# A change to a kernel

A Trainium2 kernel in raw Bass. Each change is traced through the code before it is run; then its result is given, and at the end why.

## The inputs

The reference program's inputs, by name, type and shape:

~~~text
x: float32 [16, 64, 64, 64]
L0_conv_wq: float32 [64, 64, 1, 1]
L0_conv_q_gamma: float32 [64]
L0_conv_q_beta: float32 [64]
L0_conv_q_mean: float32 [64]
L0_conv_q_var: float32 [64]
L0_conv_wk: float32 [64, 64, 3, 3]
L0_conv_k_gamma: float32 [64]
L0_conv_k_beta: float32 [64]
L0_conv_k_mean: float32 [64]
L0_conv_k_var: float32 [64]
L0_conv_wv: float32 [64, 64, 1, 1]
L0_conv_v_gamma: float32 [64]
L0_conv_v_beta: float32 [64]
L0_conv_v_mean: float32 [64]
L0_conv_v_var: float32 [64]
L0_conv_pos_h: float32 [64, 3, 1]
L0_conv_pos_w: float32 [64, 1, 3]
L0_conv_o_gamma: float32 [64]
L0_conv_o_beta: float32 [64]
L0_conv_o_mean: float32 [64]
L0_conv_o_var: float32 [64]
L1_conv_Wg: float32 [32, 64]
L1_conv_bg: float32 [32]
L1_conv_Wt: float32 [32, 64]
L1_conv_bt: float32 [32]
L1_conv_Wp: float32 [32, 64]
L1_conv_bp: float32 [32]
L1_conv_Ww: float32 [64, 32]
L1_conv_bw: float32 [64]
~~~

## The kernel

This version passes the check below. Parts that the changes do not touch are left out, as marked.

~~~python
from contextlib import ExitStack
import numpy as np
import concourse.bass as bass
from concourse import mybir
F32 = mybir.dt.float32
F16 = mybir.dt.float16
F32R = mybir.dt.float32r
ALU = mybir.AluOpType
ACT = mybir.ActivationFunctionType
AX_X = mybir.AxisListType.X
B, C, H, W = 16, 64, 64, 64
HW = H * W
K = 3
TAPS = K * K
HEADS = C // 8
CPH = C // HEADS
CI = 32
EPS = 1e-5
P = 128
PAIRS = B // 2
HP, WP = H + 2, W + 2
CH = 512
CHUNKS = HW // CH
CR = CH // W
QT = 1024
QUARTERS = HW // QT
QR = QT // W
GP = QT // 8
SPLIT = 4096.0
AV_RING = 9
MT = HW // P
STEPS = MT // 2
def layer0_attention(nc, x, consts, x1):
    with ExitStack() as ctx:
        def sb(name, shape, dt=F32):
            return ctx.enter_context(nc.sbuf_tensor(name, shape, dt))
        def sem(name):
            return ctx.enter_context(nc.semaphore(name))
# ... lines 39 to 56 left out
        spare = sb("spare", [P, 8])
# ... lines 58 to 70 left out
        acc = sb("acc", [P, 2, CH])
        xo = sb("xo", [P, 2, CH])
        ps = ctx.enter_context(nc.psum_tensor("psa", [P, 8, CH], F32))
        SPREAD, CONV = 3, 5
        const_in = sem("const_in")
        zeroed = sem("zeroed")
        bn_step = sem("bn_step")
# ... lines 78 to 81 left out
        conv_free = sem("conv_free")
        prod_ready = sem("prod_ready")
        prod_free = sem("prod_free")
# ... lines 85 to 93 left out
        av_ready = sem("av_ready")
        av_free = sem("av_free")
# ... lines 96 to 102 left out
        def steps(eng, step):
            with eng.Fori(0, PAIRS // 2 - 1) as d:
                for par in range(2):
                    with eng.Fori(0, QUARTERS) as u:
                        step(d * 2 + par, par, u, True)
            for par in range(2):
                with eng.Fori(0, QUARTERS) as u:
                    step(PAIRS - 2 + par, par, u, par == 0)
        @block.sync
        def _(sp):
            def load(hf, pair, c):
                for half, row in ((slice(0, C), 0), (slice(C, P), 1)):
                    sp.dma_start(xw[half, hf:hf + 1], x_pairs[:, bass.ds(pair, 1), :, bass.ds(c * CR + row, CR + 1), :])\
                        .then_inc(x_in[hf], 16)
            def load_next(n, pair, u, wrap):
                for hf in range(2):
                    sp.wait_ge(conv_done, 3 * (n + hf + 1))
                    if wrap:
                        load(hf, pair + 1, hf)
                    else:
                        load(hf, pair, 2 * u + 2 + hf)
            for dst, name in loads:
                sp.dma_start(dst[:], consts[name]).then_inc(const_in, 16)
            for hf in range(2):
                load(hf, 0, hf)
            with sp.Fori(0, QUARTERS - 1) as u:
                load_next(2 * u, 0, u, False)
            load_next(CHUNKS - 2, 0, 0, True)
            def step(pair, u, wrap, conv):
                g = pair * QUARTERS + u
                if conv:
                    load_next(CHUNKS + 2 * g, pair + 1, u, wrap)
                for hf in range(2):
                    sp.wait_ge(xo_ready, 2 + 2 * g + hf + 1)
                    sp.dma_start(x1_rows[:, bass.ds(pair, 1), bass.ds((u * 2 + hf) * CH, CH)],
                                 xo[:, hf:hf + 1, :]).then_inc(xo_free[hf], 16)
            with sp.Fori(0, PAIRS - 2) as pair:
                with sp.Fori(0, QUARTERS - 1) as u:
                    step(pair, u, False, True)
                step(pair, QUARTERS - 1, True, True)
            with sp.Fori(0, QUARTERS - 1) as u:
                step(PAIRS - 2, u, False, True)
            step(PAIRS - 2, QUARTERS - 1, False, False)
            with sp.Fori(0, QUARTERS) as u:
                step(PAIRS - 1, u, False, False)
            for hf in range(2):
                sp.wait_ge(xo_free[hf], 16 + 16 * B * CHUNKS // 4)
        @block.vector
        def _(dve):
# ... lines 152 to 178 left out
            def over_taps(a, h):
                return a[:, halves[h]].rearrange("p (o n) -> p o n", o=1).broadcast_to([P, TAPS, GP // 2])
            def step(pair, par, u, conv):
# ... lines 182 to 200 left out
                for h in range(2):
                    dve.wait_ge(exp_ready, 2 * g + h + 1)
                    nc.vector.tensor_reduce(lsum[:, halves[h]], attn[:, :, halves[h]].rearrange(
                        "p t n -> p n t"), AX_X, ALU.add).then_inc(sum_ready, 1)
                for h in range(2):
                    dve.wait_ge(sum_ready, 2 * g + h + 1)
# ... lines 207 to 216 left out
                for hf in range(2):
                    for t in range(TAPS):
                        dy, dx = t // K, t % K
                        a = (g * 2 + hf) * TAPS + t
                        dve.wait_ge(spread_done, a + 1)
                        dve.wait_ge(av_free, a + 1)
                        nc.vector.tensor_tensor(
                            av[:, (hf * TAPS + t) % AV_RING, :].rearrange("p (a b) -> p a b", b=W),
                            ps[:, SPREAD + (hf + t) % 2, :].rearrange("p (a b) -> p a b", b=W),
                            vp[:, par, bass.ds(u * QR + hf * CR + dy, CR), dx:dx + W],
                            ALU.mult).then_inc(av_ready, 1)
            steps(dve, step)
        @block.scalar
        def _(act):
            def evacuate(n, j, par, c):
                dst = [q[:, par, bass.ds(c * CH, CH)].rearrange("p (a b) -> p a b", b=W),
                       kp[:, par, bass.ds(c * CR + 1, CR), 1:W + 1],
                       vp[:, par, bass.ds(c * CR + 1, CR), 1:W + 1]][j]
                act.wait_ge(conv_done, 3 * n + j + 1)
                nc.scalar.activation(dst, ps[:, CONV + j, :].rearrange("p (a b) -> p a b", b=W),
                                     [ACT.Relu, ACT.Relu, ACT.Identity][j], bias=shift[:, j:j + 1],
                                     scale=inv[:, j:j + 1]).then_inc(conv_free, 1)
            act.wait_ge(bn_step, 1)
            nc.scalar.activation(root[:], veps[:], ACT.Sqrt).then_inc(root_ready, 1)
            act.wait_ge(bn_step, 8)
            act.wait_ge(zeroed, 2)
            nc.scalar.activation(root[:], mi[:], ACT.Exp).then_inc(root_ready, 1)
            with act.Fori(0, QUARTERS) as u:
                for hf in range(2):
                    for j in range(3):
                        evacuate(2 * u + hf, j, 0, 2 * u + hf)
            halves = [slice(h * GP // 2, (h + 1) * GP // 2) for h in range(2)]
            def step(pair, par, u, conv):
                g = pair * QUARTERS + u
                def next_pair(hf, js):
                    if conv:
                        for j in js:
                            evacuate(CHUNKS + 2 * g + hf, j, 1 - par, 2 * u + hf)
                act.wait_ge(av_ready, 2 + TAPS * CHUNKS * pair)
                next_pair(0, [0])
                for h in range(2):
                    act.wait_ge(sub_ready, 2 * g + h + 1)
                    nc.scalar.activation(attn[:, :, halves[h]], lsub[:, :, halves[h]],
                                         ACT.Exp).then_inc(exp_ready, 1)
                next_pair(0, [1, 2])
                for h in range(2):
                    act.wait_ge(attn_ready, 2 * g + h + 1)
                    nc.scalar.activation(attn_hi[:, :, halves[h]], attn[:, :, halves[h]], ACT.Copy,
                                         scale=SPLIT).then_inc(hi_ready, 1)
                next_pair(1, [0, 1, 2])
                for hf in range(2):
                    n = g * 2 + hf
                    act.wait_ge(av_free, AV_RING + TAPS * (n + 1))
                    act.wait_ge(xo_free[hf], 16 * (g + 1))
                    nc.scalar.activation(xo[:, hf, :], acc[:, hf, :], ACT.Relu, bias=shift[:, 3:4],
                                         scale=inv[:, 3:4]).then_inc(xo_ready, 1)
            steps(act, step)
        @block.gpsimd
        def _(pool):
            for i, (s, n) in enumerate([(conv_free, 3), (prod_free, 3), (av_ready, 2), (av_free, AV_RING),
                                        (xo_free[0], 16), (xo_free[1], 16), (xo_ready, 2)]):
                nc.gpsimd.memset(spare[:, i:i + 1], 0.0).then_inc(s, n)
            with pool.Fori(0, B * CHUNKS // 4) as g:
                for hf in range(2):
                    n = g * 2 + hf
                    for t in range(1, TAPS):
                        pool.wait_ge(av_ready, 2 + TAPS * n + t + 1)
                        if t == 1:
                            pool.wait_ge(xo_ready, n + 1)
                            first = av[:, (hf * TAPS) % AV_RING, :]
                        else:
                            pool.wait_ge(av_free, AV_RING + TAPS * n + t)
                            first = acc[:, hf, :]
                        nc.gpsimd.tensor_tensor(acc[:, hf, :], first, av[:, (hf * TAPS + t) % AV_RING, :],
                                                ALU.add).then_inc(av_free, 2 if t == 1 else 1)
        @block.tensor
        def _(pe):
            PIECES = [(0, 0)] + [(1, s) for s in range(2 * K)] + [(2, 0)]
            def pieces(m, hf, which):
                for piece in which:
                    j, s = PIECES[piece]
                    if piece == 0:
                        pe.wait_ge(x_in[hf], 32 * (m + 1))
                    if s == 0:
                        pe.wait_ge(conv_free, 3 * (2 * m + hf) + j + 1)
                    row, col = (s // K, s % K) if j == 1 else (1, 1)
                    w = [wq[:], wk[:, s, :], wv[:]][j]
                    last = j != 1 or s == 2 * K - 1
                    for i in range(2):
                        mm = nc.tensor.matmul(ps[C * i:C * i + C, CONV + j, :].rearrange("p (a b) -> p a b", b=W),
                                              w, xw[:, hf, i, row:row + CR, col:col + W],
                                              start=(s == 0), stop=last)
                    if last:
                        mm.then_inc(conv_done, 1)
            pe.wait_ge(const_in, 16 * len(loads))
            pe.wait_ge(sel_ready, 1)
            with pe.Fori(0, QUARTERS) as u:
                for hf in range(2):
                    pieces(u, hf, range(8))
            def step(pair, par, u, conv):
                g = pair * QUARTERS + u
                todo = [(hf, piece) for hf in range(2) for piece in range(8)] if conv else []
                def fill(n):
                    for _ in range(min(n, len(todo))):
                        hf, piece = todo.pop(0)
                        pieces(QUARTERS + g, hf, [piece])
                for t in range(TAPS):
                    pe.wait_ge(prod_ready, TAPS * g + t + 1)
                    for s in range(2):
                        for j in range(4):
                            mm = nc.tensor.matmul(
                                ps[32 * j:32 * j + 32, t // 4, (t % 4) * GP:(t % 4 + 1) * GP],
                                headsum[:, s, :], prod[:, t % 3, (2 * j + s) * GP:(2 * j + s + 1) * GP],
                                start=(s == 0), stop=(s == 1))
                    mm.then_inc(prod_free, 1)
                    if t in (0, 1, 3, 4, 6, 7):
                        fill(1)
                fill(8)
                pe.wait_ge(lo_ready, 2 * (g + 1))
                for hf in range(2):
                    for t in range(TAPS):
                        a = (g * 2 + hf) * TAPS + t
                        pe.wait_ge(av_ready, a + 1)
                        for i in range(4):
                            out = ps[:, SPREAD + (hf + t) % 2, i * GP:(i + 1) * GP]
                            grp = 4 * hf + i
                            nc.tensor.matmul(out, sel[:, grp, :], attn_hi[:, t, :], start=True, stop=False)
                            mm = nc.tensor.matmul(out, sel[:, grp, :], attn_lo[:, t, :], start=False, stop=True)
                        mm.then_inc(spread_done, 1)
                        if hf == 0 and t in (2, 6):
                            fill(1)
            steps(pe, step)
def layer1_attention(nc, x1, consts, out):
    with ExitStack() as ctx:
        def sb(name, shape, dt=F32):
            return ctx.enter_context(nc.sbuf_tensor(name, shape, dt))
        def sem(name):
            return ctx.enter_context(nc.semaphore(name))
        KR = 3 * CI
        w_theta = sb("w_theta", [P, 2, P])
        w_phi = sb("w_phi", [P, 2, P])
        w_out = sb("w_out", [P, 2, P])
        ident = sb("ident", [P, P])
        bias = sb("bias", [P, 2])
        bw = sb("bw", [P, 1])
        spare = sb("spare1", [P, 8])
        xb = sb("xb", [P, 2, HW])
        th = sb("th", [P, 2, HW], F32R)
        ph = sb("ph", [P, 2, HW], F32R)
        th_stage = sb("th_stage", [P, CH], F32R)
        gs = sb("gs", [P, HW])
        gt = sb("gt", [P, 2, MT, 2 * CI])
        prob = sb("prob", [P, 4, 2 * CH])
        tmax = sb("tmax", [P, 4, CHUNKS])
        nmax = sb("nmax", [P, 4])
        ysb = sb("ysb", [P, CH])
# ... lines 373 to 375 left out
        ps = ctx.enter_context(nc.psum_tensor("psb", [P, 8, CH], F32))
        YB, MISC = 6, 7
        const_in = sem("const1_in")
        set_up = sem("set_up")
        gt_zeroed = sem("gt_zeroed")
        xb_in = [sem("xb_in0"), sem("xb_in1")]
        theta_mm = sem("theta_mm")
        phi_mm = sem("phi_mm")
        theta_hi = sem("theta_hi")
        phi_hi = sem("phi_hi")
        theta_lo = sem("theta_lo")
        phi_lo = sem("phi_lo")
# ... lines 388 to 394 left out
        score_mm = sem("score_mm")
        exp_done = sem("exp_done")
        pv_done = sem("pv_done")
        y_ready = sem("y_ready")
        out_mm = sem("out_mm")
        rz_ready = sem("rz_ready")
        yn_ready = sem("yn_ready")
# ... lines 402 to 405 left out
                 (bias, "bias"), (bw, "bw")]
        QUADS = B // 4
        block = ctx.enter_context(nc.Block())
        MAX_SLOTS = [0] * STEPS
        for s in range(14):
            MAX_SLOTS[s] = 3 if s in (1, 8, 11, 12) else 2
        SLOT0 = [sum(MAX_SLOTS[:s]) for s in range(STEPS)]
        assert sum(MAX_SLOTS) == 32
        def images(eng, body, peeled=1):
            with eng.Fori(0, QUADS) as quad:
                for j in range(4):
                    b = quad * 4 + j
                    body(j, 0, b, quad)
                    with eng.Fori(1, CHUNKS - peeled) as c:
                        body(j, c, b, quad)
                    for c in range(CHUNKS - peeled, CHUNKS):
                        body(j, c, b, quad)
        def is_last(c):
            return isinstance(c, int) and c == CHUNKS - 1
        def is_first(c):
            return isinstance(c, int) and c == 0
        @block.sync
        def _(sp):
            for dst, name in loads:
                sp.dma_start(dst[:], consts[name]).then_inc(const_in, 16)
            def load(slot, pair):
                sp.dma_start(xb[:, slot:slot + 1, :], xb_rows[:, bass.ds(pair, 1), :]).then_inc(xb_in[slot], 16)
            def quad_stores(quad, last):
                for j in range(4):
                    with sp.Fori(0, CHUNKS) as c:
                        b = quad * 4 + j
                        r = C * (j % 2)
                        sp.wait_ge(o_ready, b * CHUNKS + c + 1)
                        sp.dma_start(out[bass.ds(b, 1), :, bass.ds(c * CH, CH)].rearrange("b c n -> c b n"),
                                     osb[r:r + C, :].rearrange("p (o n) -> p o n", o=1)).then_inc(o_stored, 16)
                    if j == 1:
                        load(0, 0 if last else quad * 2 + 2)
                    if j == 3 and not last:
                        load(1, quad * 2 + 3)
            load(0, 0)
            load(1, 1)
            with sp.Fori(0, QUADS - 1) as quad:
                quad_stores(quad, False)
            quad_stores(QUADS - 1, True)
            sp.wait_ge(o_stored, 16 + 16 * B * CHUNKS)
            sp.wait_ge(xb_in[0], 16 * (QUADS + 1))
        @block.gpsimd
        def _(pool):
            nc.gpsimd.memset(gt[:], 0.0).then_inc(gt_zeroed, 1)
            pool.wait_ge(gt_zeroed, 1)
            nc.gpsimd.memset(gt[:, :, :, CI:CI + 1], 1.0).then_inc(set_up, 1)
            nc.gpsimd.memset(spare[:, 0:1], 0.0).then_inc(max_free, 4)
            nc.gpsimd.memset(spare[:, 1:2], 0.0).then_inc(exp_done, 2)
            nc.gpsimd.memset(spare[:, 2:3], 0.0).then_inc(pv_done, 4)
            nc.gpsimd.memset(spare[:, 3:4], 0.0).then_inc(phi_lo, 1)
            nc.gpsimd.memset(spare[:, 4:5], 0.0).then_inc(y_ready, 1)
            nc.gpsimd.memset(spare[:, 5:6], 0.0).then_inc(yn_ready, 1)
            nc.gpsimd.memset(spare[:, 6:7], 0.0).then_inc(out_mm, 1)
            nc.gpsimd.memset(spare[:, 7:8], 0.0).then_inc(o_stored, 16)
        def pe_theta(n, j, c):
            return nc.tensor.matmul(ps[0:KR, MISC, :], w_theta[:, j % 2, 0:KR],
                                    xb[:, (j // 2) % 2, bass.ds(c * CH, CH)],
                                    start=True, stop=True).then_inc(theta_mm, 1)
        def pe_phi(n, j, c):
            return nc.tensor.matmul(ps[:, MISC, :], w_phi[:, j % 2, :],
                                    xb[:, (j // 2) % 2, bass.ds(c * CH, CH)],
                                    start=True, stop=True).then_inc(phi_mm, 1)
        @block.tensor
        def _(pe):
            def max_slot(k, m, buf, projected=None):
                if k == 0:
                    pe.wait_ge(staged, m + 1)
                if projected is not None and k == 28:
                    pe.wait_ge(phi_lo, projected)
                pe.wait_ge(max_free, 32 * m + k + 1)
                nc.tensor.matmul(ps[:, 2 + k % 4, :], th_stage[0:KR, (k % 4) * P:(k % 4 + 1) * P],
                                 ph[0:KR, buf, (k // 4) * CH:(k // 4 + 1) * CH],
                                 start=True, stop=True).then_inc(max_mm, 1)
            def max_row(m):
                pe.wait_ge(nmax_ready, m + 1)
                for i in range(4):
                    mm = nc.tensor.matmul(ps[KR:KR + 1, MISC, i * P:(i + 1) * P], nmax[:, i:i + 1],
                                          ident[:], start=True, stop=True)
                mm.then_inc(row_mm, 1)
            pe.wait_ge(const_in, 16 * len(loads))
            pe.wait_ge(xb_in[0], 16)
            pe.wait_ge(set_up, 2)
            with pe.Fori(0, CHUNKS) as c:
                pe.wait_ge(phi_lo, 1 + c)
                pe_theta(c, 0, c)
                pe.wait_ge(theta_lo, c + 1)
                pe_phi(c, 0, c)
            pe.wait_ge(phi_lo, 1 + CHUNKS)
            pe.wait_ge(phi_hi, 2 * CHUNKS)
            for k in range(32):
                max_slot(k, 0, 0)
            max_row(0)
            def body(j, c, b, quad):
                g = b * CHUNKS + c
                cur, nxt = j % 2, (j + 1) % 2
                jn = (j + 1) % 4
                mbuf = nxt if is_last(c) else cur
                projected = 1 + CHUNKS * (b + 2) if is_last(c) else None
                def weighted_sum(s):
                    pe.wait_ge(exp_done, 2 + MT * g + 2 * s + 2)
                    if s == 0:
                        pe.wait_ge(gt_ready, b + 1)
                        pe.wait_ge(y_ready, 1 + g)
                    for h in range(2):
                        mm = nc.tensor.matmul(ps[C * h:C * h + C, YB, :], gt[:, cur, 2 * s + h, :],
                                              prob[:, s % 4, h * CH:(h + 1) * CH],
                                              start=(s == 0), stop=(s == STEPS - 1))
                    mm.then_inc(pv_done, 1)
                def output(done):
                    pe.wait_ge(row_ready, done + 1)
                    pe.wait_ge(y_ready, 1 + done)
                    nc.tensor.matmul(ps[:, MISC, :], w_out[:, cur, :], ysb[:], start=True,
                                     stop=True).then_inc(out_mm, 1)
                pe.wait_ge(row_ready, g + 1)
                for s in range(STEPS):
                    slots = [SLOT0[s] + i for i in range(MAX_SLOTS[s])]
                    for k in slots[:1]:
                        max_slot(k, g + 1, mbuf, projected)
                    for h in range(2):
                        mt = 2 * s + h
                        pe.wait_ge(exp_done, MT * g + mt + 1)
                        nc.tensor.matmul(ps[:, h, :], ph[0:KR + 1, cur, mt * P:(mt + 1) * P],
                                              th[0:KR + 1, cur, bass.ds(c * CH, CH)], start=True,
                                         stop=True).then_inc(score_mm, 1)
                    if s == 1 and not is_first(c):
                        output(g)
                    if s == 7:
                        pe.wait_ge(yn_ready, 1 + g)
                        if jn == 2:
                            pe.wait_ge(xb_in[1], 16 * (quad + 1))
                        if jn == 0:
                            pe.wait_ge(xb_in[0], 16 * (quad + 2))
                        pe_theta(g, jn, c)
                    if s == 10:
                        pe.wait_ge(theta_lo, CHUNKS + g + 1)
                        pe_phi(g, jn, c)
                    for k in slots[1:2]:
                        max_slot(k, g + 1, mbuf, projected)
                    if s >= 1:
                        weighted_sum(s - 1)
                    if s == STEPS - 1:
                        pe.wait_ge(phi_hi, 2 * (CHUNKS + g + 1))
                        pe.wait_ge(phi_lo, 1 + CHUNKS + g + 1)
                        max_row(g + 1)
                    for k in slots[2:]:
                        max_slot(k, g + 1, mbuf, projected)
                weighted_sum(STEPS - 1)
                if is_last(c):
                    output(g + 1)
            images(pe, body)
        @block.scalar
        def _(act):
            def theta_upper(n, buf, c):
                act.wait_ge(theta_mm, n + 1)
                nc.scalar.activation(th[0:KR, buf, bass.ds(c * CH, CH)], ps[0:KR, MISC, :], ACT.Identity,
                                     bias=bias[0:KR, 0:1]).then_inc(theta_hi, 1)
            def phi_upper(n, buf, c, b):
                act.wait_ge(phi_mm, n + 1)
                nc.scalar.activation(ph[0:KR, buf, bass.ds(c * CH, CH)], ps[0:KR, MISC, :], ACT.Identity,
                                     bias=bias[0:KR, 1:2]).then_inc(phi_hi, 1)
                if b is not None:
                    act.wait_ge(gt_ready, b + 1)
                nc.scalar.activation(gs[KR:P, bass.ds(c * CH, CH)], ps[KR:P, MISC, :], ACT.Identity,
                                     bias=bias[KR:P, 1:2]).then_inc(phi_hi, 1)
            def row_of_maxima(m, buf, c):
                act.wait_ge(row_mm, m + 1)
                nc.scalar.activation(th[KR:KR + 1, buf, bass.ds(c * CH, CH)], ps[KR:KR + 1, MISC, :],
                                     ACT.Copy).then_inc(row_ready, 1)
            act.wait_ge(const_in, 16 * len(loads))
            with act.Fori(0, CHUNKS) as c:
                theta_upper(c, 0, c)
                phi_upper(c, 0, c, None)
            row_of_maxima(0, 0, 0)
            def body(j, c, b, quad):
                g = b * CHUNKS + c
                cur, nxt = j % 2, (j + 1) % 2
                for s in range(STEPS):
                    act.wait_ge(pv_done, STEPS * g + s + 1)
                    for h in range(2):
                        act.wait_ge(score_mm, MT * g + 2 * s + h + 1)
                        nc.scalar.activation(prob[:, s % 4, h * CH:(h + 1) * CH], ps[:, h, :],
                                             ACT.Exp).then_inc(exp_done, 1)
                    if s == 8:
                        theta_upper(CHUNKS + g, nxt, c)
                    if s == 11:
                        phi_upper(CHUNKS + g, nxt, c, b)
                    if s == STEPS - 1:
                        if is_last(c):
                            row_of_maxima(g + 1, nxt, 0)
                        else:
                            row_of_maxima(g + 1, cur, c + 1)
                act.wait_ge(pv_done, 4 + STEPS * (g + 1))
                act.wait_ge(out_mm, 1 + g)
                nc.scalar.copy(ysb[:], ps[:, YB, :]).then_inc(y_ready, 1)
            images(act, body)
        @block.vector
        def _(dve):
            def theta_lower(n, buf, c):
                part = th[2 * CI:KR, buf, bass.ds(c * CH, CH)]
                dve.wait_ge(theta_hi, n + 1)
                nc.vector.scalar_tensor_tensor(out=part, in0=ps[2 * CI:KR, MISC, :], scalar=bias[2 * CI:KR, 0:1],
                                               in1=part.bitcast(F32), op0=ALU.add,
                                               op1=ALU.subtract).then_inc(theta_lo, 1)
            def phi_lower(n, buf, c):
                part = ph[CI:2 * CI, buf, bass.ds(c * CH, CH)]
                dve.wait_ge(phi_hi, 2 * (n + 1))
                nc.vector.scalar_tensor_tensor(out=part, in0=ps[CI:2 * CI, MISC, :], scalar=bias[CI:2 * CI, 1:2],
                                               in1=part.bitcast(F32), op0=ALU.add,
                                               op1=ALU.subtract).then_inc(phi_lo, 1)
            def transpose_g(b, buf):
                dve.wait_ge(phi_hi, 2 * CHUNKS * (b + 1))
                for k in range(4):
                    src = gs[KR:P, :].rearrange("p (t k i) -> p t k i", k=4, i=CI)[:, :, k, :]
                    ins = nc.vector.transpose(gt[CI * k:CI * k + CI, buf, :, 0:CI], src)
                ins.then_inc(gt_ready, 1)
            def stage(have, buf, c):
                dve.wait_ge(theta_lo, have)
                nc.vector.tensor_scalar(th_stage[0:KR, :], th[0:KR, buf, bass.ds(c * CH, CH)].bitcast(F32),
                                        1.0, None, ALU.mult).then_inc(staged, 1)
            def reduce_slot(k, m):
                dve.wait_ge(max_mm, 32 * m + k + 1)
                nc.vector.tensor_reduce(tmax[:, k % 4, k // 4:k // 4 + 1], ps[:, 2 + k % 4, :], AX_X,
                                        ALU.max).then_inc(max_free, 1)
            def negated_maxima(m, first=False):
                dve.wait_ge(max_free, 4 + 32 * (m + 1))
                if not first:
                    dve.wait_ge(row_mm, m)
                nc.vector.tensor_reduce(nmax[:], tmax[:], AX_X, ALU.max, negate=True).then_inc(nmax_ready, 1)
            nc.vector.memset(ph[KR:KR + 1, :, :].bitcast(F32), 1.0).then_inc(set_up, 1)
            dve.wait_ge(const_in, 16 * len(loads))
            dve.wait_ge(set_up, 2)
            with dve.Fori(0, CHUNKS) as c:
                theta_lower(c, 0, c)
                phi_lower(c, 0, c)
            transpose_g(0, 0)
            stage(1, 0, 0)
            for k in range(32):
# ... lines 648 to 650 left out
            def body(j, c, b, quad):
# ... lines 652 to 654 left out
                z = C - r
                def reciprocals(done, part):
                    dve.wait_ge(out_mm, 1 + done)
                    cols = slice(part * P, (part + 1) * P)
                    nc.vector.reciprocal(rz[r:r + C, cols], ps[z:z + C, MISC, cols]).then_inc(rz_ready, 1)
                def normalized(done):
                    dve.wait_ge(rz_ready, 4 * done)
                    nc.vector.tensor_tensor(yn[r:r + C, :], ps[r:r + C, MISC, :], rz[r:r + C, :],
                                            ALU.mult).then_inc(yn_ready, 1)
                def finished(done, oc):
                    dve.wait_ge(yn_ready, 1 + done)
                    dve.wait_ge(o_stored, 16 * done)
                    nc.vector.scalar_tensor_tensor(out=osb[r:r + C, :], in0=yn[r:r + C, :],
                                                   scalar=bw[r:r + C, :],
                                                   in1=xb[r:r + C, j // 2, bass.ds(oc * CH, CH)],
                                                   op0=ALU.add, op1=ALU.add).then_inc(o_ready, 1)
                for s in range(STEPS):
                    for k in range(SLOT0[s], SLOT0[s] + MAX_SLOTS[s]):
                        reduce_slot(k, g + 1)
                    if not is_first(c):
                        if 2 <= s <= 5:
                            reciprocals(g, s - 2)
                        if s == 5:
                            normalized(g)
                        if s == 6:
                            finished(g, c - 1)
                    if s == 8:
                        theta_lower(CHUNKS + g, nxt, c)
                    if s == 11:
                        phi_lower(CHUNKS + g, nxt, c)
                negated_maxima(g + 1)
                if isinstance(c, int) and c >= CHUNKS - 2:
# ... lines 687 to 696 left out
def conv_attention_kernel(nc, x, consts, out):
    x1 = nc.dram_tensor("x1_scratch", [B, C, HW], F32, kind="Internal").ap()
    layer0_attention(nc, x, consts, x1)
    layer1_attention(nc, x1, consts, out)
def lay_out(a):
# ... lines 702 to 728 left out
    for i in range(2):
        rows = slice(C * i, C * i + C)
        for r in range(3):
            z["w_theta"][rows, i, CI * r:CI * r + CI] = a["L1_conv_Wt"].T
            z["w_phi"][rows, i, CI * r:CI * r + CI] = a["L1_conv_Wp"].T
        z["w_phi"][rows, i, 3 * CI:] = a["L1_conv_Wg"].T
        for h in range(2):
            z["w_out"][C * h:C * h + CI, i, rows] = a["L1_conv_Ww"].T
            z["w_out"][C * h + CI, i, C - C * i:2 * C - C * i] = 1
    z["ident"] = np.eye(P, dtype=f)
    none = np.zeros(CI, f)
    z["bias"] = np.stack([np.concatenate([a["L1_conv_bt"]] * 3 + [none]),
# ... lines 741 to 743 left out
def kernel(**inputs):
# ... lines 745 to 752 left out
    aps = {name: nc.dram_tensor(f"in_{name}", v.shape, mybir.dt.from_np(v.dtype), kind="ExternalInput").ap()
           for name, v in arrays.items()}
    out = nc.dram_tensor("out_0_dram", (B, C, HW), F32, kind="ExternalOutput").ap()
# ... lines 756 to 759 left out
~~~

## The check

Each version is built for the chip and then run in the instruction-level simulator with its race detector on. The run must end, and the outputs must be finite and agree with the reference within bounds. A version can fail by a data race, a semaphore race, a deadlock, NaN or inf, wrong values, a read of memory that it has not written, or a refusal by the build. The simulator fills memory that was never written with NaN and refuses most reads of bytes that still belong to an earlier tile.

## Change 1, to the kernel above

~~~diff
--- before.py
+++ after.py
@@ -29,7 +29,10 @@
 SPLIT = 4096.0
 AV_RING = 9
 MT = HW // P
-STEPS = MT // 2
+STEPS = -(-MT // 3)
+SUMS = STEPS - 1
+ZRING = SUMS // 2
+PRING = MT // 2
 def layer0_attention(nc, x, consts, x1):
     with ExitStack() as ctx:
         def sb(name, shape, dt=F32):
@@ -71,7 +74,7 @@
         acc = sb("acc", [P, 2, CH])
         xo = sb("xo", [P, 2, CH])
         ps = ctx.enter_context(nc.psum_tensor("psa", [P, 8, CH], F32))
-        SPREAD, CONV = 3, 5
+        SPREAD, CONV = 2, 5
         const_in = sem("const_in")
         zeroed = sem("zeroed")
         bn_step = sem("bn_step")
@@ -222,7 +225,7 @@
                         dve.wait_ge(av_free, a + 1)
                         nc.vector.tensor_tensor(
                             av[:, (hf * TAPS + t) % AV_RING, :].rearrange("p (a b) -> p a b", b=W),
-                            ps[:, SPREAD + (hf + t) % 2, :].rearrange("p (a b) -> p a b", b=W),
+                            ps[:, SPREAD + t % 3, :].rearrange("p (a b) -> p a b", b=W),
                             vp[:, par, bass.ds(u * QR + hf * CR + dy, CR), dx:dx + W],
                             ALU.mult).then_inc(av_ready, 1)
             steps(dve, step)
@@ -252,7 +255,7 @@
                     if conv:
                         for j in js:
                             evacuate(CHUNKS + 2 * g + hf, j, 1 - par, 2 * u + hf)
-                act.wait_ge(av_ready, 2 + TAPS * CHUNKS * pair)
+                act.wait_ge(av_ready, 3 + TAPS * CHUNKS * pair)
                 next_pair(0, [0])
                 for h in range(2):
                     act.wait_ge(sub_ready, 2 * g + h + 1)
@@ -273,14 +276,14 @@
             steps(act, step)
         @block.gpsimd
         def _(pool):
-            for i, (s, n) in enumerate([(conv_free, 3), (prod_free, 3), (av_ready, 2), (av_free, AV_RING),
+            for i, (s, n) in enumerate([(conv_free, 3), (prod_free, 3), (av_ready, 3), (av_free, AV_RING),
                                         (xo_free[0], 16), (xo_free[1], 16), (xo_ready, 2)]):
                 nc.gpsimd.memset(spare[:, i:i + 1], 0.0).then_inc(s, n)
             with pool.Fori(0, B * CHUNKS // 4) as g:
                 for hf in range(2):
                     n = g * 2 + hf
                     for t in range(1, TAPS):
-                        pool.wait_ge(av_ready, 2 + TAPS * n + t + 1)
+                        pool.wait_ge(av_ready, 3 + TAPS * n + t + 1)
                         if t == 1:
                             pool.wait_ge(xo_ready, n + 1)
                             first = av[:, (hf * TAPS) % AV_RING, :]
@@ -338,7 +341,7 @@
                         a = (g * 2 + hf) * TAPS + t
                         pe.wait_ge(av_ready, a + 1)
                         for i in range(4):
-                            out = ps[:, SPREAD + (hf + t) % 2, i * GP:(i + 1) * GP]
+                            out = ps[:, SPREAD + t % 3, i * GP:(i + 1) * GP]
                             grp = 4 * hf + i
                             nc.tensor.matmul(out, sel[:, grp, :], attn_hi[:, t, :], start=True, stop=False)
                             mm = nc.tensor.matmul(out, sel[:, grp, :], attn_lo[:, t, :], start=False, stop=True)
@@ -359,14 +362,16 @@
         ident = sb("ident", [P, P])
         bias = sb("bias", [P, 2])
         bw = sb("bw", [P, 1])
-        spare = sb("spare1", [P, 8])
+        spare = sb("spare1", [P, 9])
         xb = sb("xb", [P, 2, HW])
         th = sb("th", [P, 2, HW], F32R)
         ph = sb("ph", [P, 2, HW], F32R)
         th_stage = sb("th_stage", [P, CH], F32R)
         gs = sb("gs", [P, HW])
-        gt = sb("gt", [P, 2, MT, 2 * CI])
-        prob = sb("prob", [P, 4, 2 * CH])
+        gt = sb("gt", [P, 2, MT, CI])
+        ones = sb("ones", [P, CI])
+        prob = sb("prob", [P, PRING, CH])
+        psum3 = sb("psum3", [P, ZRING, CH])
         tmax = sb("tmax", [P, 4, CHUNKS])
         nmax = sb("nmax", [P, 4])
         ysb = sb("ysb", [P, CH])
@@ -377,7 +382,7 @@
         YB, MISC = 6, 7
         const_in = sem("const1_in")
         set_up = sem("set_up")
-        gt_zeroed = sem("gt_zeroed")
+        ones_zeroed = sem("ones_zeroed")
         xb_in = [sem("xb_in0"), sem("xb_in1")]
         theta_mm = sem("theta_mm")
         phi_mm = sem("phi_mm")
@@ -395,6 +400,8 @@
         score_mm = sem("score_mm")
         exp_done = sem("exp_done")
         pv_done = sem("pv_done")
+        pair_added = sem("pair_added")
+        z_ready = sem("z_ready")
         y_ready = sem("y_ready")
         out_mm = sem("out_mm")
         rz_ready = sem("rz_ready")
@@ -406,9 +413,7 @@
                  (bias, "bias"), (bw, "bw")]
         QUADS = B // 4
         block = ctx.enter_context(nc.Block())
-        MAX_SLOTS = [0] * STEPS
-        for s in range(14):
-            MAX_SLOTS[s] = 3 if s in (1, 8, 11, 12) else 2
+        MAX_SLOTS = [3] * (STEPS - 3) + [4, 4, 0]
         SLOT0 = [sum(MAX_SLOTS[:s]) for s in range(STEPS)]
         assert sum(MAX_SLOTS) == 32
         def images(eng, body, peeled=1):
@@ -451,23 +456,43 @@
             sp.wait_ge(xb_in[0], 16 * (QUADS + 1))
         @block.gpsimd
         def _(pool):
-            nc.gpsimd.memset(gt[:], 0.0).then_inc(gt_zeroed, 1)
-            pool.wait_ge(gt_zeroed, 1)
-            nc.gpsimd.memset(gt[:, :, :, CI:CI + 1], 1.0).then_inc(set_up, 1)
+            nc.gpsimd.memset(ones[:], 0.0).then_inc(ones_zeroed, 1)
+            pool.wait_ge(ones_zeroed, 1)
+            nc.gpsimd.memset(ones[:, 0:1], 1.0).then_inc(set_up, 1)
+            pool.wait_ge(set_up, 1)
+            nc.gpsimd.memset(ph[KR:KR + 1, 1, :].bitcast(F32), 1.0).then_inc(set_up, 1)
+            pool.wait_ge(set_up, 3)
             nc.gpsimd.memset(spare[:, 0:1], 0.0).then_inc(max_free, 4)
             nc.gpsimd.memset(spare[:, 1:2], 0.0).then_inc(exp_done, 2)
-            nc.gpsimd.memset(spare[:, 2:3], 0.0).then_inc(pv_done, 4)
-            nc.gpsimd.memset(spare[:, 3:4], 0.0).then_inc(phi_lo, 1)
+            nc.gpsimd.memset(spare[:, 2:3], 0.0).then_inc(pv_done, STEPS)
+            nc.gpsimd.memset(spare[:, 8:9], 0.0).then_inc(z_ready, SUMS)
+            nc.gpsimd.memset(spare[:, 3:4], 0.0).then_inc(phi_lo, 2)
             nc.gpsimd.memset(spare[:, 4:5], 0.0).then_inc(y_ready, 1)
             nc.gpsimd.memset(spare[:, 5:6], 0.0).then_inc(yn_ready, 1)
             nc.gpsimd.memset(spare[:, 6:7], 0.0).then_inc(out_mm, 1)
             nc.gpsimd.memset(spare[:, 7:8], 0.0).then_inc(o_stored, 16)
-        def pe_theta(n, j, c):
-            return nc.tensor.matmul(ps[0:KR, MISC, :], w_theta[:, j % 2, 0:KR],
+            def step(g, t):
+                n = t // 3
+                dst = psum3[:, n % ZRING, :]
+                if n >= ZRING:
+                    pool.wait_ge(pv_done, STEPS + STEPS * g + (n - ZRING + 1) + 1)
+                else:
+                    pool.wait_ge(pv_done, STEPS * g + (n + SUMS - ZRING + 1) + 1)
+                pool.wait_ge(exp_done, 2 + MT * g + t + 2)
+                nc.gpsimd.tensor_tensor(dst, prob[:, t % PRING, :], prob[:, (t + 1) % PRING, :],
+                                        ALU.add).then_inc(pair_added, 1)
+                pool.wait_ge(exp_done, 2 + MT * g + t + 3)
+                pool.wait_ge(pair_added, SUMS * g + n + 1)
+                nc.gpsimd.tensor_tensor(dst, dst, prob[:, (t + 2) % PRING, :], ALU.add).then_inc(z_ready, 1)
+            with pool.Fori(0, B * CHUNKS) as g:
+                for n in range(SUMS):
+                    step(g, 3 * n)
+        def pe_theta(n, j, c, bank=MISC):
+            return nc.tensor.matmul(ps[0:KR, bank, :], w_theta[:, j % 2, 0:KR],
                                     xb[:, (j // 2) % 2, bass.ds(c * CH, CH)],
                                     start=True, stop=True).then_inc(theta_mm, 1)
-        def pe_phi(n, j, c):
-            return nc.tensor.matmul(ps[:, MISC, :], w_phi[:, j % 2, :],
+        def pe_phi(n, j, c, bank=MISC):
+            return nc.tensor.matmul(ps[:, bank, :], w_phi[:, j % 2, :],
                                     xb[:, (j // 2) % 2, bass.ds(c * CH, CH)],
                                     start=True, stop=True).then_inc(phi_mm, 1)
         @block.tensor
@@ -489,13 +514,14 @@
                 mm.then_inc(row_mm, 1)
             pe.wait_ge(const_in, 16 * len(loads))
             pe.wait_ge(xb_in[0], 16)
-            pe.wait_ge(set_up, 2)
-            with pe.Fori(0, CHUNKS) as c:
-                pe.wait_ge(phi_lo, 1 + c)
-                pe_theta(c, 0, c)
-                pe.wait_ge(theta_lo, c + 1)
-                pe_phi(c, 0, c)
-            pe.wait_ge(phi_lo, 1 + CHUNKS)
+            pe.wait_ge(set_up, 3)
+            with pe.Fori(0, CHUNKS // 2) as cc:
+                for par in range(2):
+                    c = 2 * cc + par
+                    pe.wait_ge(phi_lo, 1 + c)
+                    pe_theta(c, 0, c, 2 * par)
+                    pe_phi(c, 0, c, 2 * par + 1)
+            pe.wait_ge(phi_lo, 2 + CHUNKS)
             pe.wait_ge(phi_hi, 2 * CHUNKS)
             for k in range(32):
                 max_slot(k, 0, 0)
@@ -505,16 +531,25 @@
                 cur, nxt = j % 2, (j + 1) % 2
                 jn = (j + 1) % 4
                 mbuf = nxt if is_last(c) else cur
-                projected = 1 + CHUNKS * (b + 2) if is_last(c) else None
+                projected = 2 + CHUNKS * (b + 2) if is_last(c) else None
                 def weighted_sum(s):
-                    pe.wait_ge(exp_done, 2 + MT * g + 2 * s + 2)
+                    tiles = range(3 * s, min(3 * s + 3, MT))
+                    pe.wait_ge(exp_done, 2 + MT * g + tiles[-1] + 1)
                     if s == 0:
                         pe.wait_ge(gt_ready, b + 1)
                         pe.wait_ge(y_ready, 1 + g)
-                    for h in range(2):
-                        mm = nc.tensor.matmul(ps[C * h:C * h + C, YB, :], gt[:, cur, 2 * s + h, :],
-                                              prob[:, s % 4, h * CH:(h + 1) * CH],
-                                              start=(s == 0), stop=(s == STEPS - 1))
+                    for t in tiles:
+                        mm = nc.tensor.matmul(ps[CI * (t % 3):CI * (t % 3) + CI, YB, :], gt[:, cur, t, :],
+                                              prob[:, t % PRING, :], start=(t < 3), stop=(t >= MT - 3))
+                    zs = []
+                    if s >= 1:
+                        pe.wait_ge(z_ready, SUMS + SUMS * g + s)
+                        zs.append(psum3[:, (s - 1) % ZRING, :])
+                    if s == STEPS - 1:
+                        zs += [prob[:, t % PRING, :] for t in tiles]
+                    for i, z in enumerate(zs):
+                        mm = nc.tensor.matmul(ps[KR:P, YB, :], ones[:], z, start=(s == 1),
+                                              stop=(s == STEPS - 1 and i == len(zs) - 1))
                     mm.then_inc(pv_done, 1)
                 def output(done):
                     pe.wait_ge(row_ready, done + 1)
@@ -524,97 +559,98 @@
                 pe.wait_ge(row_ready, g + 1)
                 for s in range(STEPS):
                     slots = [SLOT0[s] + i for i in range(MAX_SLOTS[s])]
-                    for k in slots[:1]:
-                        max_slot(k, g + 1, mbuf, projected)
-                    for h in range(2):
-                        mt = 2 * s + h
-                        pe.wait_ge(exp_done, MT * g + mt + 1)
-                        nc.tensor.matmul(ps[:, h, :], ph[0:KR + 1, cur, mt * P:(mt + 1) * P],
-                                              th[0:KR + 1, cur, bass.ds(c * CH, CH)], start=True,
+                    for t in range(3 * s, min(3 * s + 3, MT)):
+                        if slots:
+                            max_slot(slots.pop(0), g + 1, mbuf, projected)
+                        pe.wait_ge(exp_done, MT * g + t + 1)
+                        nc.tensor.matmul(ps[:, t % 2, :], ph[0:KR + 1, cur, t * P:(t + 1) * P],
+                                         th[0:KR + 1, cur, bass.ds(c * CH, CH)], start=True,
                                          stop=True).then_inc(score_mm, 1)
                     if s == 1 and not is_first(c):
                         output(g)
-                    if s == 7:
+                    if s == 5:
                         pe.wait_ge(yn_ready, 1 + g)
                         if jn == 2:
                             pe.wait_ge(xb_in[1], 16 * (quad + 1))
                         if jn == 0:
                             pe.wait_ge(xb_in[0], 16 * (quad + 2))
                         pe_theta(g, jn, c)
-                    if s == 10:
+                    if s == 7:
                         pe.wait_ge(theta_lo, CHUNKS + g + 1)
                         pe_phi(g, jn, c)
-                    for k in slots[1:2]:
-                        max_slot(k, g + 1, mbuf, projected)
                     if s >= 1:
                         weighted_sum(s - 1)
+                    for k in slots:
+                        max_slot(k, g + 1, mbuf, projected)
                     if s == STEPS - 1:
                         pe.wait_ge(phi_hi, 2 * (CHUNKS + g + 1))
-                        pe.wait_ge(phi_lo, 1 + CHUNKS + g + 1)
+                        pe.wait_ge(phi_lo, 2 + CHUNKS + g + 1)
                         max_row(g + 1)
-                    for k in slots[2:]:
-                        max_slot(k, g + 1, mbuf, projected)
                 weighted_sum(STEPS - 1)
                 if is_last(c):
                     output(g + 1)
             images(pe, body)
         @block.scalar
         def _(act):
-            def theta_upper(n, buf, c):
+            def theta_upper(n, buf, c, bank=MISC):
                 act.wait_ge(theta_mm, n + 1)
-                nc.scalar.activation(th[0:KR, buf, bass.ds(c * CH, CH)], ps[0:KR, MISC, :], ACT.Identity,
+                nc.scalar.activation(th[0:KR, buf, bass.ds(c * CH, CH)], ps[0:KR, bank, :], ACT.Identity,
                                      bias=bias[0:KR, 0:1]).then_inc(theta_hi, 1)
-            def phi_upper(n, buf, c, b):
+            def phi_upper(n, buf, c, b, bank=MISC):
                 act.wait_ge(phi_mm, n + 1)
-                nc.scalar.activation(ph[0:KR, buf, bass.ds(c * CH, CH)], ps[0:KR, MISC, :], ACT.Identity,
+                nc.scalar.activation(ph[0:KR, buf, bass.ds(c * CH, CH)], ps[0:KR, bank, :], ACT.Identity,
                                      bias=bias[0:KR, 1:2]).then_inc(phi_hi, 1)
                 if b is not None:
                     act.wait_ge(gt_ready, b + 1)
-                nc.scalar.activation(gs[KR:P, bass.ds(c * CH, CH)], ps[KR:P, MISC, :], ACT.Identity,
+                nc.scalar.activation(gs[KR:P, bass.ds(c * CH, CH)], ps[KR:P, bank, :], ACT.Identity,
                                      bias=bias[KR:P, 1:2]).then_inc(phi_hi, 1)
             def row_of_maxima(m, buf, c):
                 act.wait_ge(row_mm, m + 1)
                 nc.scalar.activation(th[KR:KR + 1, buf, bass.ds(c * CH, CH)], ps[KR:KR + 1, MISC, :],
                                      ACT.Copy).then_inc(row_ready, 1)
             act.wait_ge(const_in, 16 * len(loads))
-            with act.Fori(0, CHUNKS) as c:
-                theta_upper(c, 0, c)
-                phi_upper(c, 0, c, None)
+            with act.Fori(0, CHUNKS // 2) as cc:
+                for par in range(2):
+                    c = 2 * cc + par
+                    theta_upper(c, 0, c, 2 * par)
+                    phi_upper(c, 0, c, None, 2 * par + 1)
             row_of_maxima(0, 0, 0)
             def body(j, c, b, quad):
                 g = b * CHUNKS + c
                 cur, nxt = j % 2, (j + 1) % 2
-                for s in range(STEPS):
-                    act.wait_ge(pv_done, STEPS * g + s + 1)
-                    for h in range(2):
-                        act.wait_ge(score_mm, MT * g + 2 * s + h + 1)
-                        nc.scalar.activation(prob[:, s % 4, h * CH:(h + 1) * CH], ps[:, h, :],
-                                             ACT.Exp).then_inc(exp_done, 1)
-                    if s == 8:
+                for t in range(MT):
+                    if t >= PRING:
+                        act.wait_ge(pv_done, STEPS + STEPS * g + (t - PRING) // 3 + 1)
+                        act.wait_ge(z_ready, SUMS + SUMS * g + (t - PRING) // 3 + 1)
+                    else:
+                        act.wait_ge(pv_done, STEPS * g + (t + PRING) // 3 + 1)
+                        act.wait_ge(z_ready, SUMS * g + min((t + PRING) // 3 + 1, SUMS))
+                    act.wait_ge(score_mm, MT * g + t + 1)
+                    nc.scalar.activation(prob[:, t % PRING, :], ps[:, t % 2, :], ACT.Exp).then_inc(exp_done, 1)
+                    if t == 18:
                         theta_upper(CHUNKS + g, nxt, c)
-                    if s == 11:
+                    if t == 24:
                         phi_upper(CHUNKS + g, nxt, c, b)
-                    if s == STEPS - 1:
-                        if is_last(c):
-                            row_of_maxima(g + 1, nxt, 0)
-                        else:
-                            row_of_maxima(g + 1, cur, c + 1)
-                act.wait_ge(pv_done, 4 + STEPS * (g + 1))
+                if is_last(c):
+                    row_of_maxima(g + 1, nxt, 0)
+                else:
+                    row_of_maxima(g + 1, cur, c + 1)
+                act.wait_ge(pv_done, STEPS + STEPS * (g + 1))
                 act.wait_ge(out_mm, 1 + g)
                 nc.scalar.copy(ysb[:], ps[:, YB, :]).then_inc(y_ready, 1)
             images(act, body)
         @block.vector
         def _(dve):
-            def theta_lower(n, buf, c):
+            def theta_lower(n, buf, c, bank=MISC):
                 part = th[2 * CI:KR, buf, bass.ds(c * CH, CH)]
                 dve.wait_ge(theta_hi, n + 1)
-                nc.vector.scalar_tensor_tensor(out=part, in0=ps[2 * CI:KR, MISC, :], scalar=bias[2 * CI:KR, 0:1],
+                nc.vector.scalar_tensor_tensor(out=part, in0=ps[2 * CI:KR, bank, :], scalar=bias[2 * CI:KR, 0:1],
                                                in1=part.bitcast(F32), op0=ALU.add,
                                                op1=ALU.subtract).then_inc(theta_lo, 1)
-            def phi_lower(n, buf, c):
+            def phi_lower(n, buf, c, bank=MISC):
                 part = ph[CI:2 * CI, buf, bass.ds(c * CH, CH)]
                 dve.wait_ge(phi_hi, 2 * (n + 1))
-                nc.vector.scalar_tensor_tensor(out=part, in0=ps[CI:2 * CI, MISC, :], scalar=bias[CI:2 * CI, 1:2],
+                nc.vector.scalar_tensor_tensor(out=part, in0=ps[CI:2 * CI, bank, :], scalar=bias[CI:2 * CI, 1:2],
                                                in1=part.bitcast(F32), op0=ALU.add,
                                                op1=ALU.subtract).then_inc(phi_lo, 1)
             def transpose_g(b, buf):
@@ -636,12 +672,14 @@
                 if not first:
                     dve.wait_ge(row_mm, m)
                 nc.vector.tensor_reduce(nmax[:], tmax[:], AX_X, ALU.max, negate=True).then_inc(nmax_ready, 1)
-            nc.vector.memset(ph[KR:KR + 1, :, :].bitcast(F32), 1.0).then_inc(set_up, 1)
+            nc.vector.memset(ph[KR:KR + 1, 0, :].bitcast(F32), 1.0).then_inc(set_up, 1)
             dve.wait_ge(const_in, 16 * len(loads))
-            dve.wait_ge(set_up, 2)
-            with dve.Fori(0, CHUNKS) as c:
-                theta_lower(c, 0, c)
-                phi_lower(c, 0, c)
+            dve.wait_ge(set_up, 3)
+            with dve.Fori(0, CHUNKS // 2) as cc:
+                for par in range(2):
+                    c = 2 * cc + par
+                    theta_lower(c, 0, c, 2 * par)
+                    phi_lower(c, 0, c, 2 * par + 1)
             transpose_g(0, 0)
             stage(1, 0, 0)
             for k in range(32):
@@ -672,15 +710,16 @@
                     for k in range(SLOT0[s], SLOT0[s] + MAX_SLOTS[s]):
                         reduce_slot(k, g + 1)
                     if not is_first(c):
-                        if 2 <= s <= 5:
-                            reciprocals(g, s - 2)
-                        if s == 5:
+                        if s in (2, 3):
+                            reciprocals(g, 2 * s - 4)
+                            reciprocals(g, 2 * s - 3)
+                        if s == 3:
                             normalized(g)
-                        if s == 6:
+                        if s == 4:
                             finished(g, c - 1)
+                    if s == 6:
+                        theta_lower(CHUNKS + g, nxt, c)
                     if s == 8:
-                        theta_lower(CHUNKS + g, nxt, c)
-                    if s == 11:
                         phi_lower(CHUNKS + g, nxt, c)
                 negated_maxima(g + 1)
                 if isinstance(c, int) and c >= CHUNKS - 2:
@@ -732,9 +771,9 @@
             z["w_theta"][rows, i, CI * r:CI * r + CI] = a["L1_conv_Wt"].T
             z["w_phi"][rows, i, CI * r:CI * r + CI] = a["L1_conv_Wp"].T
         z["w_phi"][rows, i, 3 * CI:] = a["L1_conv_Wg"].T
-        for h in range(2):
-            z["w_out"][C * h:C * h + CI, i, rows] = a["L1_conv_Ww"].T
-            z["w_out"][C * h + CI, i, C - C * i:2 * C - C * i] = 1
+        for h in range(3):
+            z["w_out"][CI * h:CI * h + CI, i, rows] = a["L1_conv_Ww"].T
+        z["w_out"][3 * CI, i, C - C * i:2 * C - C * i] = 1
     z["ident"] = np.eye(P, dtype=f)
     none = np.zeros(CI, f)
     z["bias"] = np.stack([np.concatenate([a["L1_conv_bt"]] * 3 + [none]),
~~~

### Trace

1. The diff, hunk by hunk.
 - Constants: STEPS 16→11, SUMS 10, ZRING 5, PRING 16.
 - Layer 0: SPREAD 3→2, bank index `t % 3` (banks 2, 3, 4), av_ready credit 2→3, with the ACT and Pool waits shifted.
 - Layer 1 buffers: spare 9 columns, gt [P,2,MT,CI], new ones, prob as 16 tiles, new psum3, new ones_zeroed, pair_added and z_ready.
 - MAX_SLOTS is regrouped.
 - Pool: ones and half of the ph row memset, credits, and a loop of three-tile sums.
 - PE: preamble on banks 0-3, weighted_sum in quadrants 0-2 with Z in quadrant 3, steps renumbered.
 - ACT: one wait pair per tile. DVE: bank arguments, three set_up increments, renumbered steps.
 - w_out: three copies plus row 96.

2. Layer 0 spread ring. a = 9n+t and 9 is divisible by 3, so bank `t % 3` equals a%3. `pe.wait_ge(av_ready, a + 1)` with credit 3 means product a-3 is done: a=0, 1, 2 pass on credit; a=3 needs product 0. At a=9 (t=0, bank 2), product 6 is required, and it used bank 2. ACT's and Pool's waits move by the same 1. Closed.

3. Does spread bank 2 collide with logits t=8 (`t // 4` = 2)? Spread starts after `lo_ready, 2 * (g + 1)`, behind exp, sum and attn of the same step. In the other direction, logits t=8 of g+1 wait for `prod_ready` 9(g+1)+9, while product t=6 of hf=1 may still be read by DVE. The DVE product lines are left out. If they stand in step before the av products, as the strict FIFO queue suggests, the last prod increment follows that read. No printed line shows a fault.

4. Space in layer 1: weights and ident 3.5 KiB, xb, th, ph 96, th_stage 2, gs 16, gt 8, prob 32, psum3 10, ysb 2, and a few more 2 KiB tiles. About 176 KiB against roughly 208 usable. `spare[:, 8:9]` fits nine columns.

5. Slots: [3]*8+[4,4,0] has 11 entries with sum 32. SLOT0 is 0,3,...,24,28,32. k=28 falls in s=9; phi is issued at s=7 and phi_lower runs on DVE at s=8 after slots 24-27. For c=7 of image b, projected = 2+8(b+2), and phi_lower(8b+15) brings phi_lo to exactly that. No cycle: ACT reaches phi_upper after exp 24, whose score PE issues in s=8, before k=28.

6. Preamble. phi_lo has credit 2. c=0 and c=1 pass on it, using banks 0/1 and 2/3. c=2 waits for 3, which is phi_lower(0), behind both phi_hi increments and, by DVE order, theta_lower(0). Banks 0/1 are then free. c=7 waits for 8, phi_lower(5), the last user of banks 2/3. `wait_ge(phi_lo, 2 + CHUNKS)` frees all before max slots use banks 2-5.

7. prob ring. At t<16, slot t last held tile t+16 of chunk g-1, whose step is (t+16)//3. PE's count after it is 11g+(t+16)//3+1, as waited. t=0 at g=0 asks 6 of credit 11; t=15 asks 11. At t=16 the wait is 11+11g+1, weighted_sum(0); at t=31, weighted_sum(5). z_ready counts likewise: `min(..., SUMS)` handles tiles 30 and 31, which only PE reads, in weighted_sum(10).

8. psum3 ring. weighted_sum(s) reads psum3[(s-1)%5]. Pool n=5 overwrites slot 0 after pv_done 11+11g+2, weighted_sum(1), its reader. n=0 waits 11g+7, weighted_sum(6) of the previous chunk, reader of n=5. n=9 waits for weighted_sum(5). The self-dependency of the second add is held by pair_added 10g+n+1. exp_done thresholds 2+32g+t+2 and +3 cover tiles t+1 and t+2.

9. Accumulation. Tiles 0, 1, 2 start quadrants 0, 1, 2 of YB; tiles 29, 30, 31 stop 2, 0, 1. Quadrant 3 starts once at s=1, and stops on the last of three at s=10. The Trainium skill's PSUM page states that a first_mm clears bank × quadrant, so the four groups do not disturb one another. ones is 32 wide, so rows 96-127 are all written: row 96 holds Z, the others 0. w_out row 96 spreads Z; three copies of Ww.T sum the partial rows. Values agree.

10. Is gt fully written without the removed memset? `gt[CI*k:CI*k+CI, buf, :, 0:CI]` for k=0..3 covers all 128 partitions and all 32 columns before gt_ready. Yes. YB reuse is guarded by y_ready 1+g.

11. MISC. output(g) at s=1, reciprocals at DVE s=2,3 (parts 0,1 then 2,3), normalized at 3 and `yn_ready, 1 + g` before theta at s=5. theta_lower at s=6 precedes phi at PE s=7, and max_row follows phi_lo. DVE reduces slots 18-20 before theta_lower, so PE's slots up to 23 do not block. No deadlock.

12. set_up now has three increments: Pool's `memset(ones[:, 0:1], 1.0)`, DVE's `memset(ph[KR:KR + 1, 0, :]...)`, and Pool's memset of ph buffer 1. Pool executes `pool.wait_ge(set_up, 1)` between its own two. What meets that threshold? DVE's memset stands at the head of its stream with no wait before it, so its +1 is unordered with Pool's first. Value 1 can come from either. The earlier code waited only for the full total of 2, and kept ones-like zeroing on its own semaphore; ones_zeroed still does that here.

13. Does any data depend on it? The next memset writes the ph row, not ones, and every consumer waits for 3, the full total. Memory is safe, but the wait itself can be met by different increments, which is the semaphore-race condition irrespective of data. The ambiguity is present on every schedule, since nothing orders DVE's increment with Pool's wait.

14. Other credits: PE's pv_done increments come after ACT's wait for at least 6, hence after Pool's 11. z_ready is incremented by Pool alone. phi_lo's DVE increments follow Pool's +2 through PE. Each of those is unambiguous.

15. Weighing. The rings, banks, counts and arithmetic close. The one fault met is `pool.wait_ge(set_up, 1)`, early in layer 1, satisfiable by either DVE or Pool. It harms no data, so a lenient check might pass it. The forecast is a semaphore race, with a pass as the alternative; the riskiest access in that case is bank 2 shared by logits and spread, closed by lo_ready one way and by unprinted DVE order the other.

Verdict before the run: it fails with a semaphore race (chance of passing: 40 in 100).

### Result

The version failed with a semaphore race.

~~~text
SemaphoreRace: Pool (I-4215) waits for semaphore $126 set_up >= 1, which can be met by DVE (I-12541) (incremented it to 1) and also by Pool (I-4213) (incremented it to 2): on hardware the wait may pass after either.
~~~

## Trying a fix

Steps 12 and 13 found this fault: Pool's wait for set_up >= 1 accepts either the increment of DVE (I-12541) or that of Pool (I-4213). It protects no bytes, so dropping this one wait suffices; every remaining set_up wait needs all three increments.

~~~diff
--- before.py
+++ after.py
@@ -460,5 +460,4 @@
             pool.wait_ge(ones_zeroed, 1)
             nc.gpsimd.memset(ones[:, 0:1], 1.0).then_inc(set_up, 1)
-            pool.wait_ge(set_up, 1)
             nc.gpsimd.memset(ph[KR:KR + 1, 1, :].bitcast(F32), 1.0).then_inc(set_up, 1)
             pool.wait_ge(set_up, 3)
~~~

Without the partial wait, Pool, DVE and PE wait only for set_up at its full total of 3, so no subset of the increments can meet a wait. Pool's two memsets may now overlap in time, but they write ones and ph, which are separate tensors. Counts and space stay as they were. The remaining risk is a second fault further on, in the prob or psum3 rings, whose thresholds close on a recount, or in unprinted lines. Chance of passing: 84 in 100.

The patched version failed with a data race.

~~~text
RaceCondition: Serialization hazard (Pool instruction with Q7 core 6 writing SBUF partitions 96-111 then Pool instruction with Q7 core 0 writing SBUF partitions 96-111): the earlier instruction is Pool instruction #557 and engine Pool is only synchronized with Pool instructions through #556 when the current instruction issues; two Q7 cores both reading, or both writing, the same 16 SBUF partitions at the same time can corrupt data and hang the Pool engine (seen on trn2 hardware). Make the Pool engine wait for the earlier instruction's completion before it issues the current one.
Earlier instruction:
I-4213 :  PL Memset wait:S[ones_zeroed]>=1 out=[dt.float32@ones_set:[[32, 128], [1, 1]]] mode=Const constant=1065353216  update:S[set_up]++1
Current instruction:
I-4214 :  PL Memset out=[dt.float32@ph_set+790528:[[8192, 1], [1, 4096]]] mode=Const constant=1065353216  update:S[set_up]++1
~~~

### A second try, on top of the first

The set_up race is gone, but the first patch fell short: the removed wait also kept two Pool memsets apart, a duty its cause denied. I-4213 writes `ones[:, 0:1]` from partition 0, so core 6 serves partitions 96-111. I-4214 writes ph row KR = 96, and its cores are counted from that start, so core 0 serves 96-111. Pool is synchronized only through #556, while I-4213 is #557. Separate tensors do not help, because the hazard lies in two cores writing the same partitions. A repair needs a wait that only I-4213 can meet. ones_zeroed is set by Pool alone: I-4213 raises it to 2 and Pool waits for 2. The ph memset then adds 2 to set_up, which keeps the total of 3 with DVE's 1.

~~~diff
--- before.py
+++ after.py
@@ -459,6 +459,7 @@
             nc.gpsimd.memset(ones[:], 0.0).then_inc(ones_zeroed, 1)
             pool.wait_ge(ones_zeroed, 1)
-            nc.gpsimd.memset(ones[:, 0:1], 1.0).then_inc(set_up, 1)
-            nc.gpsimd.memset(ph[KR:KR + 1, 1, :].bitcast(F32), 1.0).then_inc(set_up, 1)
+            nc.gpsimd.memset(ones[:, 0:1], 1.0).then_inc(ones_zeroed, 1)
+            pool.wait_ge(ones_zeroed, 2)
+            nc.gpsimd.memset(ph[KR:KR + 1, 1, :].bitcast(F32), 1.0).then_inc(set_up, 2)
             pool.wait_ge(set_up, 3)
             nc.gpsimd.memset(spare[:, 0:1], 0.0).then_inc(max_free, 4)
~~~

ones_zeroed reaches 2 only when the second ones memset completes, so the ph memset starts behind it. The wait for set_up >= 3 needs Pool's 2 and DVE's 1, and it also covers both ones memsets through Pool's wait. It holds back the spare memsets, which return to partition 0, until the ph memset is done. No semaphore or space is added. The rest of layer 1 remains the risk, since the check may have stopped before its rings ran. Chance of passing: 86 in 100.

The patched version passed the check.

The run confirms that the check finds neither the semaphore race nor the Pool hazard; the patched version was not run on a chip. The patch cures both and gives up the overlap of those two memsets. Two readings go too far. "The removed wait also kept two Pool memsets apart" holds only when Pool's increment met it. "A repair needs a wait that only I-4213 can meet": `pool.wait_ge(set_up, 2)` would also cover it, while waiting for DVE too.

## Why change 1 failed

The rule for the semaphore comes from the message: a threshold must not be reachable by different unordered increments. Before the change, DVE and PE waited on `set_up` only for the full total of 2, and Pool did not wait on it at all.

The second run gives another rule. In a Pool compute instruction the Q7 cores are counted from the start partition of the operand. The Trainium skill's GPSIMD Engine Reference states that consecutive Pool instructions are not a barrier between the cores. Two neighbouring instructions that start at partitions 0 and 96 and both write, or both read, the same 16 partitions through different cores therefore need a wait between them, even if their bytes differ. Here both write in partitions 96-111.

Before the change DVE wrote the row of `ph` for both buffers, and Pool's set-up memsets all began at partition 0. Moving buffer 1 to Pool made the wait between the memsets necessary. Because DVE alone could meet it, the wait in the failing version did not prove that the `ones` memset had ended, so the ambiguity was not harmless.

The trace in hindsight. The forecast of a semaphore race was right. Step 12 decided it: "Value 1 can come from either". Step 13 rightly saw that the bytes differ and that all consumers wait for 3, but its "Memory is safe" is wrong, and so is step 15's "It harms no data". The run of the first patch shows that the two Pool memsets need order between them, and a wait that DVE can meet does not give it. Step 15's hedge that "a lenient check might pass it" rested on the same mistake.

One phrase in step 1 is wrong too: it lists "three set_up increments" under DVE, but DVE makes one increment and its wait now asks for 3, as step 12 has it. The recounts hold: 32 slots with k=28 at s=9, `pv_done` thresholds 6 and 11 for t=0 and t=15, and three final matmuls into quadrant 3. Step 3 rested on left-out lines of DVE's `step` for the order of logits and spread in bank 2. The patched version leaves the rings, banks and credits untouched and passes, which supports steps 2 to 11 in the simulator only.

To carry over. When a change adds an increment to a semaphore that several engines raise, or a wait below its full total, list every increment that can reach that threshold. Unless one fixed set must have made it, the checker reports a semaphore race. Before calling such a wait harmless or removing it, compare the start partitions of the Pool instructions on its two sides and the partitions that they cover: where two cores would both write, or both read, the same 16 partitions, separate bytes do not make them safe.
